# Projection phase of the attention kernel: the split-part staging ring, the start-up mask pipeline and the first unit's row maxima are rearranged

A Trainium2 kernel in raw Bass, reviewed for correctness before it was run.

## The reference

~~~python
import numpy as np
import jax
import jax.numpy as jnp
def _softmax(x, axis=-1):
    return jax.nn.softmax(x, axis=axis)
def _gelu(x):
    return jax.nn.gelu(x, approximate=True)
def _silu(x):
    return jax.nn.silu(x)
def _sigmoid(x):
    return jax.nn.sigmoid(x)
def _layernorm(x, axis=-1, eps=1e-05):
    m = jnp.mean(x, axis=axis, keepdims=True)
    v = jnp.var(x, axis=axis, keepdims=True)
    return (x - m) / jnp.sqrt(v + eps)
def _scatter_add(tgt, idx, src, axis=0):
    return tgt.at[idx].add(src)
def _segment_sum(src, seg, n):
    return jax.ops.segment_sum(src, seg, n)
kernel_name = 'mk_seq_postln_d1_jaxref_r8_9b6055'
def setup_inputs(seed: int=0):
    np.random.seed(seed)
    _w = jnp.asarray
    def _L0_attn_setup():
        import jax, jax.numpy as jnp
        import numpy as np
        import math
        NUM_HEADS = 16
        TPMS_WEIGHT = 0.3
        TWO_PI = 2.0 * math.pi
        def _tpms_mask(L, phase, threshold, temperature):
            pos = jnp.arange(L, dtype=jnp.float32) / L * TWO_PI
            pq = pos[None, :, None] + phase[:, 0][:, None, None]
            pk = pos[None, None, :] + phase[:, 1][:, None, None]
            pz = (pos[None, :, None] + pos[None, None, :]) * 0.5 + phase[:, 2][:, None, None]
            t = jax.lax.stop_gradient(threshold)
            val = jnp.sin(pq) * jnp.cos(pk) + jnp.sin(pk) * jnp.cos(pz) + jnp.sin(pz) * jnp.cos(pq) - t
            return jax.nn.sigmoid(val / (temperature + 1e-06))
        key = jax.random.key(seed)
        ks = jax.random.split(key, 8)
        B, L, H = (2, 256, 128)
        nh = NUM_HEADS
        std = 0.02
        x = jax.random.normal(ks[0], (B, L, H), dtype=jnp.float32)
        Wq = jax.random.normal(ks[1], (H, H), dtype=jnp.float32) * std
        Wk = jax.random.normal(ks[2], (H, H), dtype=jnp.float32) * std
        Wv = jax.random.normal(ks[3], (H, H), dtype=jnp.float32) * std
        Wo = jax.random.normal(ks[4], (H, H), dtype=jnp.float32) * std
        bq = jnp.zeros((H,), jnp.float32)
        bk = jnp.zeros((H,), jnp.float32)
        bv = jnp.zeros((H,), jnp.float32)
        bo = jnp.zeros((H,), jnp.float32)
        phase = jax.random.normal(ks[5], (nh, 3), dtype=jnp.float32) * 0.5
        threshold = jnp.array(0.0, jnp.float32)
        temperature = jnp.array(1.0, jnp.float32)
        return {'x': x, 'Wq': Wq, 'bq': bq, 'Wk': Wk, 'bk': bk, 'Wv': Wv, 'bv': bv, 'Wo': Wo, 'bo': bo, 'phase': phase, 'threshold': threshold, 'temperature': temperature}
    _L0_attn_in = _L0_attn_setup()
    def _L0_ffn_setup():
        import jax, jax.numpy as jnp
        import numpy as np
        NUM_EXPERTS = 8
        TOP_K = 2
        DIM = 128
        HIDDEN = 512
        B, S = (4, 256)
        key = jax.random.key(seed)
        ks = jax.random.split(key, 6)
        scale = 0.02
        x = jax.random.normal(ks[0], (B, S, DIM), dtype=jnp.float32)
        wg = jax.random.normal(ks[1], (NUM_EXPERTS, DIM), dtype=jnp.float32) * scale
        bg = jnp.zeros((NUM_EXPERTS,), dtype=jnp.float32)
        Wgate = jax.random.normal(ks[2], (NUM_EXPERTS, HIDDEN, DIM), dtype=jnp.float32) * scale
        Wup = jax.random.normal(ks[3], (NUM_EXPERTS, HIDDEN, DIM), dtype=jnp.float32) * scale
        Wdown = jax.random.normal(ks[4], (NUM_EXPERTS, DIM, HIDDEN), dtype=jnp.float32) * scale
        return {'x': x, 'wg': wg, 'bg': bg, 'Wgate': Wgate, 'Wup': Wup, 'Wdown': Wdown}
    _L0_ffn_in = _L0_ffn_setup()
    _d = {'L0_attn_x': _L0_attn_in['x'], 'L0_attn_Wq': _L0_attn_in['Wq'], 'L0_attn_bq': _L0_attn_in['bq'], 'L0_attn_Wk': _L0_attn_in['Wk'], 'L0_attn_bk': _L0_attn_in['bk'], 'L0_attn_Wv': _L0_attn_in['Wv'], 'L0_attn_bv': _L0_attn_in['bv'], 'L0_attn_Wo': _L0_attn_in['Wo'], 'L0_attn_bo': _L0_attn_in['bo'], 'L0_attn_phase': _L0_attn_in['phase'], 'L0_attn_threshold': _L0_attn_in['threshold'], 'L0_attn_temperature': _L0_attn_in['temperature'], 'L0_ffn_wg': _L0_ffn_in['wg'], 'L0_ffn_bg': _L0_ffn_in['bg'], 'L0_ffn_Wgate': _L0_ffn_in['Wgate'], 'L0_ffn_Wup': _L0_ffn_in['Wup'], 'L0_ffn_Wdown': _L0_ffn_in['Wdown']}
    _x0 = _d['L0_attn_x']
    _d['L0_attn_x'] = jax.random.normal(jax.random.fold_in(jax.random.key(seed), 1), (8, 512, 128), dtype=_x0.dtype)
    del _x0
    return _d
def reference(L0_attn_x, L0_attn_Wq, L0_attn_bq, L0_attn_Wk, L0_attn_bk, L0_attn_Wv, L0_attn_bv, L0_attn_Wo, L0_attn_bo, L0_attn_phase, L0_attn_threshold, L0_attn_temperature, L0_ffn_wg, L0_ffn_bg, L0_ffn_Wgate, L0_ffn_Wup, L0_ffn_Wdown):
    def _L0_attn_ref(x, Wq, bq, Wk, bk, Wv, bv, Wo, bo, phase, threshold, temperature):
        import jax, jax.numpy as jnp
        import numpy as np
        import math
        NUM_HEADS = 16
        TPMS_WEIGHT = 0.3
        TWO_PI = 2.0 * math.pi
        def _tpms_mask(L, phase, threshold, temperature):
            pos = jnp.arange(L, dtype=jnp.float32) / L * TWO_PI
            pq = pos[None, :, None] + phase[:, 0][:, None, None]
            pk = pos[None, None, :] + phase[:, 1][:, None, None]
            pz = (pos[None, :, None] + pos[None, None, :]) * 0.5 + phase[:, 2][:, None, None]
            t = jax.lax.stop_gradient(threshold)
            val = jnp.sin(pq) * jnp.cos(pk) + jnp.sin(pk) * jnp.cos(pz) + jnp.sin(pz) * jnp.cos(pq) - t
            return jax.nn.sigmoid(val / (temperature + 1e-06))
        B, L, H = x.shape
        nh = NUM_HEADS
        hd = H // nh
        scale = math.sqrt(hd)
        Q = (x @ Wq + bq).reshape(B, L, nh, hd).transpose(0, 2, 1, 3)
        K = (x @ Wk + bk).reshape(B, L, nh, hd).transpose(0, 2, 1, 3)
        V = (x @ Wv + bv).reshape(B, L, nh, hd).transpose(0, 2, 1, 3)
        scores = jnp.einsum('bhqd,bhkd->bhqk', Q, K) / scale
        mask = _tpms_mask(L, phase, threshold, temperature)
        scores = scores + TPMS_WEIGHT * jnp.log(mask + 1e-06)[None]
        attn = jax.nn.softmax(scores, axis=-1)
        out = jnp.einsum('bhqk,bhkd->bhqd', attn, V)
        out = out.transpose(0, 2, 1, 3).reshape(B, L, H)
        return out @ Wo + bo
    def _L0_ffn_ref(x, wg, bg, Wgate, Wup, Wdown):
        import jax, jax.numpy as jnp
        import numpy as np
        NUM_EXPERTS = 8
        TOP_K = 2
        DIM = 128
        HIDDEN = 512
        B, S = (4, 256)
        b, s, d = x.shape
        xf = x.reshape(-1, d)
        T = xf.shape[0]
        logits = xf @ wg.T + bg
        vals, idx = jax.lax.top_k(logits, TOP_K)
        masked = jnp.full_like(logits, -jnp.inf)
        rows = jnp.arange(T)[:, None]
        masked = masked.at[rows, idx].set(vals)
        weights = jax.nn.softmax(masked, axis=-1)
        out = jnp.zeros_like(xf)
        for e in range(NUM_EXPERTS):
            g = xf @ Wgate[e].T
            u = xf @ Wup[e].T
            h = g * jax.nn.sigmoid(g) * u
            out = out + h @ Wdown[e].T * weights[:, e:e + 1]
        return out.reshape(b, s, d)
    x = L0_attn_x
    x = _layernorm(x + _L0_attn_ref(x, L0_attn_Wq, L0_attn_bq, L0_attn_Wk, L0_attn_bk, L0_attn_Wv, L0_attn_bv, L0_attn_Wo, L0_attn_bo, L0_attn_phase, L0_attn_threshold, L0_attn_temperature), axis=-1)
    x = _layernorm(x + _L0_ffn_ref(x, L0_ffn_wg, L0_ffn_bg, L0_ffn_Wgate, L0_ffn_Wup, L0_ffn_Wdown), axis=-1)
    return x
_drawn_inputs = setup_inputs
def setup_inputs(seed=0):
    import zlib
    import numpy as np
    out = dict(_drawn_inputs(seed))
    spreads = {'L0_attn_bq': (0.0, 0.8),
     'L0_attn_bk': (0.0, 0.8),
     'L0_attn_bv': (0.0, 0.379),
     'L0_attn_bo': (0.0, 0.1),
     'L0_ffn_bg': (0.0, 0.8)}
    factors = {'L0_attn_Wq': 8.0,
     'L0_attn_Wk': 8.0,
     'L0_attn_Wv': 8.0,
     'L0_attn_Wo': 2.942,
     'L0_attn_phase': 8.0,
     'L0_ffn_wg': 8.0,
     'L0_ffn_Wgate': 6.833,
     'L0_ffn_Wup': 6.81,
     'L0_ffn_Wdown': 6.808}
    for name, (base, spread) in spreads.items():
        noise = np.random.default_rng([zlib.crc32(name.encode()), seed]).standard_normal(out[name].shape)
        drawn = base * np.exp(spread * noise) if base else spread * noise
        out[name] = jnp.asarray(drawn.astype(out[name].dtype))
    for name, factor in factors.items():
        out[name] = (out[name] * factor).astype(out[name].dtype)
    return out
~~~

## The kernel before

This version passed the check below.

Parts that the change does not touch are left out, as marked.

~~~python
import math
from contextlib import ExitStack
import numpy as np
import concourse.bass as bass
from concourse import mybir
F32 = mybir.dt.float32
BF16 = mybir.dt.bfloat16
F16 = mybir.dt.float16
I32 = mybir.dt.int32
U32 = mybir.dt.uint32
ALU = mybir.AluOpType
ACT = mybir.ActivationFunctionType
AX = mybir.AxisListType
P = 128
B, L, H = 8, 512, 128
T = B * L
NH, HD = 16, 8
NE, HID = 8, 512
NT = T // P
QB = 4
NU = NH * (B // QB)
KC = L // P
UC = QB * L
ROWS = 6 * HD
MROW = 64
NF = 5
QK_LOADS = 7 * 16
RING = 4
TW = 2 * P
ET = 2 * T // TW + NE
EB = ET * TW // P
XR = 4
AHEAD = 3
EW = (NE - 1) * HID + P
OG = 8
EARLY = {6: (0, 6), 7: (6, 16)}
POOL_Q, POOL_Q_END = 388, 160
YT = 4
SX, SW = 256.0, 64.0
C_COLS = 2 * P + 5 * 64 + NE + EB
EPS = 1e-5
TPMS = 0.3
TWO_PI = 2.0 * math.pi
C1 = 6.28125
C2 = TWO_PI - C1
MAGIC = 1.5 * 2.0 ** 23
def pool_queries(g, u):
    return POOL_Q_END if isinstance(g, int) and u >= NU - 2 else POOL_Q
# ... lines 49 to 56 left out
def build(nc, a, out):
    ctx = ExitStack()
    with ctx:
        def sb(name, shape, dt=F32):
            return ctx.enter_context(nc.sbuf_tensor(name, shape, dt))
        def sem(name):
            return ctx.enter_context(nc.semaphore(name))
        def dram(name, shape, dt=F32):
            return nc.dram_tensor(name, shape, dt, kind="Internal").ap()
        qk_dram = dram("qk_parts", (3, 2, P, T), BF16)
        f_dram = dram("mask_key_factors", (P, NF, 64))
        g_dram = dram("mask_query_factors", (P, NF, 64))
        o_dram = dram("head_outputs", (NH, HD + 1, T))
        x1_dram = dram("first_norm", (T, H))
        y_dram = dram("expert_rows", (2 * T + ET * TW, H))
        arena = sb("arena", [P, 16384])
        probs = [arena[:, 2048 * i:2048 * (i + 1)] for i in range(KC)]
        qs = [arena[:, 8192 + 1024 * i:8192 + 1024 * (i + 1)].bitcast(BF16) for i in range(RING)]
        ks = [arena[:, 12288 + 1024 * i:12288 + 1024 * (i + 1)].bitcast(BF16) for i in range(RING)]
        qkf = [arena[:, 1024 + 1024 * i:2048 + 1024 * i].rearrange("p (s t) -> p s t", s=2) for i in range(2)]
        qkr = [arena[:, 3072 + 1024 * i:4096 + 1024 * i].rearrange("p (s t) -> p s t", s=2) for i in range(2)]
        parts = [arena[:, 5120 + 1536 * i:6656 + 1536 * i].bitcast(BF16).rearrange(
            "p (n s t) -> p n s t", n=3, s=2) for i in range(2)]
        tok_tiles = lambda ap: ap.rearrange("p (t c) -> p t c", c=H)
        x1 = tok_tiles(arena[:, 0:NT * H])
        oT = [arena[:, 4096 + 512 * i:4608 + 512 * i] for i in range(2)]
        aT = [arena[:, 5120 + 512 * i:5632 + 512 * i] for i in range(2)]
        x1T = [arena[:, 6144 + 512 * i:6656 + 512 * i] for i in range(2)]
        wpart = [[arena[:, 7168 + 2048 * (2 * w + n):7168 + 2048 * (2 * w + n + 1)].bitcast(F16) for n in range(2)]
                 for w in range(2)]
        RC = 15360
        rconst = arena[:, RC:RC + P + EB + 2 * NT + 1]
        iota_p, spare_row = rconst[:, 0:P], rconst[:, P:P + EB]
        number1 = rconst[:, P + EB:P + EB + 2 * NT]
        partition = rconst[:, P + EB + 2 * NT:]
        RC += P + EB + 2 * NT + 1
        source, result = (arena[:, RC + EB * k:RC + EB * (k + 1)] for k in range(2))
        RC += 2 * EB
        place, tile_of, gatew = (arena[:, RC + 2 * NT * k:RC + 2 * NT * (k + 1)] for k in range(3))
        pos_i, pos_m, pos_d = (arena[:, RC + 2 * NT * k:RC + 2 * NT * (k + 1)].bitcast(I32) for k in range(3, 6))
        RC += 12 * NT
        gidx, sidx = ([arena[:, RC + 8 * k + 2 * i:RC + 8 * k + 2 * i + 2].bitcast(I32) for i in range(XR)]
                      for k in range(2))
        v_all = sb("v_all", [P, NH, NT, HD + 1])
# ... lines 101 to 117 left out
        l_buf = sb("l_buf", [P, 2, L])
        at_j = [arena[:, 4096 + 512 * i:4608 + 512 * i].bitcast(F16).rearrange("p (m j) -> p m j", m=OG)
                for i in range(3)]
        at_i = [arena[:, 5632 + 320 * i:5952 + 320 * i].bitcast(F16).rearrange("p (m i) -> p m i", m=OG)
                for i in range(3)]
        at_v = [part.bitcast(F16).rearrange("p (m v i) -> p m v i", m=OG, v=2)
                for part in [spare[:, 3400:4040]] + [e[:].rearrange("p i t -> p (i t)")[:, 0:640] for e in e_buf]]
        den, rden = e_buf[0][:, 0, :], e_buf[0][:, 1, :]
        l_flat = l_buf[:].rearrange("p i t -> p (i t)")
        yo = [l_flat[:, TW * i:TW * (i + 1)] for i in range(XR)]
        xT = [[e_buf[1][:, 0, P * (2 * i + n):P * (2 * i + n + 1)].bitcast(F16) for n in range(2)] for i in range(2)]
        fac = [sb(f"fac{i}", [NF, 2, 8, 64]) for i in range(2)]
        o_sb = [sb(f"o_sb{i}", [P, L]) for i in range(2)]
        xbo = sb("xbo", [P, NT, H])
        wgate = sb("wgate", [P, NE * HID])
        xb = [wgate[:, b * L:(b + 1) * L] for b in range(B)]
        wup = sb("wup", [P, NE * HID])
        wdown = sb("wdown", [P, NE * HID])
        z_all = tok_tiles(wgate[:])
        yg = [[tok_tiles(wup[:, YT * H * (2 * i + s):YT * H * (2 * i + s + 1)]) for s in range(2)] for i in range(4)]
        wqkvo = sb("wqkvo", [P, 4, H])
        bqs = sb("bqs", [P, 1])
        tmp1 = sb("tmp1", [P, 4])
        ang = sb("ang", [P, 3, 64])
        rnd = sb("rnd", [P, 3, 64])
        aby = sb("aby", [P, 3, 64])
        sn = sb("sn", [P, 3, 64])
        cs = sb("cs", [P, 3, 64])
        fk = sb("fk", [P, NF, 64])
        gq = sb("gq", [P, NF, 64])
        bias = sb("bias", [P, 5])
        cpack = sb("cpack", [P, C_COLS])
        ident, tri = cpack[:, 0:P], cpack[:, P:2 * P]
        pos = cpack[:, 2 * P:2 * P + 5 * 64].rearrange("p (k t) -> p k t", k=5)
        iota8, iotat = cpack[:, C_COLS - EB - NE:C_COLS - EB], cpack[:, C_COLS - EB:C_COLS]
        ipack = sb("ipack", [P, 3 + 2 + NE])
        ph, bqk, wr = ipack[:, 0:3], ipack[:, 3:5], ipack[:, 5:5 + NE]
        rows = sb("rows", [P, 2 * H + NE + 2])
        bvb, bob, bgb, tt = rows[:, 0:H], rows[:, H:2 * H], rows[:, 2 * H:2 * H + NE], rows[:, 2 * H + NE:]
        bias2 = sb("bias2", [P, 1])
        neg_max = sb("neg_max", [P, RING, 16])
        m_parts = sb("m_parts", [16, RING, 2, P], BF16)
        sd = sb("sd", [P, NT])
# ... lines 161 to 174 left out
        banks = [ctx.enter_context(nc.psum_tensor(f"bank{i}", [P, 1024], F32)) for i in range(4)]
        st = [banks[0], banks[1]]
        sm = [banks[2][:, 0:512], banks[2][:, 512:1024]]
        pv = banks[3][:, 0:512]
        misc = banks[3][:, 512:1024]
        names = """consts_loaded weights_loaded expert_w_loaded trig_ready sincos_ready
        factors_ready proj_ready v_ready evac_done v_used split_step split_done xbo_ready
        st_ready exp_done sm_ready sm_done mt_ready mt_used msub
        val_ready val_used clamp_done ln_done mask_ready
        v_cur_ready pv_step pv_evac pool_mul dve_mul pv_init x_tok_loaded p1_ready sp_turn pool_turn sel_loaded
        den_loaded rden_ready bc_ready aT_ready y_ready resid_ready stats_done mv_done sd_ready
        x1_ready x1_stored x1t_ready x1t_copied logit_ready edelta_ready rw_ready count_ready slots_ready
        tiles_ready top_ready lg_taken dlink zeroed
        route_loaded w_scaled w_split norm_ready place_ready tile_ready row_ready part_ready table_step y1_ready meta_ready
        xT_ready xhi_ready xlo_ready gu_ready silu_done h_ready down_done yo_ready
        z_ready z_stats sd2_ready out_ready stored f_stored """.split()
        S = {n: sem(n) for n in names}
        s2 = {n: [sem(f"{n}{i}") for i in range(k)] for n, k in
              (("x_loaded", B), ("parts_stored", 2), ("qk_loaded", 4), ("m_loaded", 4), ("fac_loaded", 2),
               ("o_stored", 2), ("oT_loaded", 2), ("xs_loaded", XR), ("yg_loaded", 4), ("y_scattered", XR))}
        shift = edp
        block = ctx.enter_context(nc.Block())
        def loop(eng, first, last, body, peel_last):
            body(first)
            with eng.Fori(first + 1, last - (1 if peel_last else 0)) as g:
                body(g)
            if peel_last:
                body(last - 1)
        @block.sync
        def _(sp):
            sp.dma_start(xb[0], a["xT"][:, 0:L]).then_inc(s2["x_loaded"][0], 16)
            for t, n in ((ipack, "ipack"), (cpack, "cpack")):
                sp.dma_start(t[:], a[n]).then_inc(S["consts_loaded"], 16)
            for b in range(2, B, 2):
                sp.dma_start(xb[b], a["xT"][:, b * L:(b + 1) * L]).then_inc(s2["x_loaded"][b], 16)
            sp.wait_ge(S["factors_ready"], 1)
            sp.dma_start(f_dram, fk[:]).then_inc(S["f_stored"], 16)
            sp.dma_start(g_dram, gq[:]).then_inc(S["f_stored"], 16)
            sp.wait_ge(S["f_stored"], 32)
            def load_fac(slot_, hv):
                for s, dr in ((0, f_dram), (1, g_dram)):
                    sp.dma_start(fac[slot_][:, s], dr[bass.ds(hv * 8, 8)].rearrange("c f t -> f c t")
                                 ).then_inc(s2["fac_loaded"][slot_], 16)
            def load_qk(r, head, q):
                at = 0
                for n in (3, 2, 1):
                    rows = slice(at * HD, (at + n) * HD)
                    sp.dma_start(qs[r][rows, :], qk_dram[3 - n, 0, bass.ds(head * HD, HD), q * UC:(q + 1) * UC]
                                 .unsqueeze(0).broadcast_to([n, HD, UC])).then_inc(s2["qk_loaded"][r], 16)
                    sp.dma_start(ks[r][rows, :], qk_dram[0:n, 1, bass.ds(head * HD, HD), q * UC:(q + 1) * UC]
                                 ).then_inc(s2["qk_loaded"][r], 16)
                    at += n
                sp.dma_start(qs[r][MROW:MROW + 2, :], ks[r][MROW + 2:MROW + 4, :]).then_inc(s2["qk_loaded"][r], 16)
            def store_max(r):
                for n in range(2):
                    sp.dma_start(qs[r][MROW + n:MROW + n + 1, :], m_parts[:, r, n, :]
                                 ).then_inc(s2["m_loaded"][r], 16)
            def store_o(par, head, q):
                for b in range(QB):
                    c = (q * QB + b) * L
                    sp.dma_start(o_dram[bass.ds(head, 1), :, c:c + L], o_sb[par][32 * b:32 * b + HD + 1, :]
                                 ).then_inc(s2["o_stored"][par], 16)
            def store_parts(b):
                sp.wait_ge(S["split_done"], b + 1)
                sp.dma_start(qk_dram[:, :, :, b * L:(b + 1) * L].rearrange("n s p t -> p n s t"),
                             parts[b % 2]).then_inc(s2["parts_stored"][b % 2], 16)
            load_fac(0, 0)
            load_fac(1, 1)
            sp.wait_ge(S["zeroed"], 2)
            for q in range(2):
                for b in range(4 * q, 4 * q + 4):
                    store_parts(b)
                for i in range(2):
                    sp.wait_ge(s2["parts_stored"][i], 16 * 2 * (q + 1))
                load_qk(q, 0, q)
            for q in range(2):
                load_qk(2 + q, 1, q)
            sp.wait_ge(S["mt_used"], 1)
            store_max(0)
            def attend(g):
                peeled = isinstance(g, int)
                for r in range(4):
                    u = 4 * g + r
                    lastg = peeled and g == NU // 4 - 1
                    if not (lastg and r == 3):
                        wait_alone(sp, S["sp_turn"], S["mt_used"], u + 2)
                        store_max((r + 1) % 4)
                    if peeled and g == 0:
                        if r < 3:
                            sp.dma_start(((wgate, wup, wdown)[r])[:], a[("Wgate", "Wup", "Wdown")[r]]
                                         ).then_inc(S["expert_w_loaded"], 16)
                        else:
# ... lines 267 to 312 left out
        def _(pe):
            mm = nc.tensor.matmul
            def project(b):
                i = b % 2
                pe.wait_ge(s2["x_loaded"][b], 16)
                wait(pe, S["evac_done"], b - 1)
                for s in range(2):
                    last = mm(st[i][:, s * L:(s + 1) * L], wqkvo[:, s, :], xb[b], start=True, stop=True)
                last.then_inc(S["proj_ready"], 1)
                wait(pe, S["v_used"], b - 1)
                for c in range(4):
                    last = mm(sm[i][:, c * P:(c + 1) * P], xb[b][:, c * P:(c + 1) * P], wqkvo[:, 2, :],
                              start=True, stop=True)
                last.then_inc(S["v_ready"], 1)
            def s_chunk(r, b, c, k):
                pe.wait_ge(S["sm_done"], k - 1) if not (isinstance(k, int) and k < 2) else None
                mm(sm[c % 2], qs[r][:, b * L + c * P:b * L + (c + 1) * P], ks[r][:, b * L:(b + 1) * L],
                   start=True, stop=True).then_inc(S["sm_ready"], 1)
            def turn_max(r, u):
                pe.wait_ge(S["sm_done"], 16 * (u + 1))
                nc.tensor.transpose(misc[0:16, 0:P], neg_max[:, r, :], ident).then_inc(S["mt_ready"], 1)
            def mask_arg(par, kc):
                mm(misc, fac[par][:, 0].rearrange("f c t -> f (c t)")[:, kc * P:(kc + 1) * P],
                   fac[par][:, 1].rearrange("f c t -> f (c t)"), start=True, stop=True
                   ).then_inc(S["val_ready"], 1)
            pe.wait_ge(S["weights_loaded"], 16)
            pe.wait_ge(S["pv_init"], 1)
            for b in range(B):
                if b == 4:
                    pe.wait_ge(s2["fac_loaded"][0], 32)
                if b == 6:
                    pe.wait_ge(s2["fac_loaded"][1], 32)
                if b in (4, 5, 6):
                    wait(pe, S["val_used"], 2 * (b - 4))
                    mask_arg((b - 4) // 2, 2 * (b - 4) % 4)
                project(b)
                if b in (4, 5, 6):
                    pe.wait_ge(S["val_used"], 2 * (b - 4) + 1)
                    mask_arg((b - 4) // 2, 2 * (b - 4) % 4 + 1)
                if b in EARLY:
                    if b == 6:
                        pe.wait_ge(s2["qk_loaded"][0], QK_LOADS)
                    for k in range(*EARLY[b]):
                        wait(pe, S["sm_done"], k)
                        mm(pv, qs[0][:, k * P:(k + 1) * P], ks[0][:, k // 4 * L:(k // 4 + 1) * L],
                           start=True, stop=True).then_inc(S["sm_ready"], 1)
            pe.wait_ge(S["evac_done"], B)
            pe.wait_ge(S["v_used"], B)
            pe.wait_ge(S["val_used"], 6)
            turn_max(0, 0)
            pe.wait_ge(s2["qk_loaded"][1], QK_LOADS)
            for k in range(16):
                s_chunk(1, k // 4, k % 4, 16 + k)
            def sums(par, kc, n, u):
                pe.wait_ge(S["pool_mul"], n + 1)
                pe.wait_ge(S["dve_mul"], n + 1)
                if kc == 0:
                    wait(pe, S["pv_evac"], u)
                hpar, q = par
                for b in range(QB):
                    last = mm(pv[32 * b:32 * b + HD + 1, :], v_cur[hpar][:, (q * QB + b) * KC + kc, :],
                              probs[kc][:, b * L:(b + 1) * L], start=(kc == 0), stop=(kc == KC - 1))
                last.then_inc(S["pv_step"], 1)
            def attend(g):
                peeled = isinstance(g, int)
                for r in range(4):
# ... lines 379 to 381 left out
                    for kc in range(KC):
                        n = 4 * u + kc
                        if kc == 0:
                            pe.wait_ge(s2["m_loaded"][r], 32 * (g + 1))
                            if not last_s:
                                pe.wait_ge(s2["qk_loaded"][r2], QK_LOADS * (g + (1 if r < 2 else 2)))
                        for half in range(2):
                            wait(pe, S["exp_done"], 2 * n + half - 1)
# ... lines 390 to 397 left out
                        if kc == 0 and not (peeled and u == NU - 1):
                            wait(pe, S["val_used"], 6 + 2 * u) if not (peeled and u > NU - 4) else None
                            turn_max((r + 1) % 4, u + 1)
                        if kc in (1, 2) and not (peeled and u + 3 >= NU):
                            if kc == 1:
                                pe.wait_ge(S["mt_used"], u + 2)
                                hv = (r + 3) // 2
                                pe.wait_ge(s2["fac_loaded"][hv % 2], 32 * (g + 1 + hv // 2))
                            else:
                                pe.wait_ge(S["val_used"], 6 + 2 * u + 1)
                            mask_arg(((r + 3) // 2) % 2, 2 * ((r + 3) % 2) + kc - 1)
                        if not last_s:
# ... lines 410 to 424 left out
            def spread(b):
                wait(pe, S["aT_ready"], b - 1)
                mm(st[b % 2][:, 0:L], sel[:, b, :], rden, start=True, stop=True).then_inc(S["bc_ready"], 1)
            def turn_x1(b):
                pe.wait_ge(S["x1_ready"], 4 * (b + 1))
# ... lines 430 to 464 left out
            mm(misc[:, 0:256], tri, av, start=True, stop=True)
            mm(misc[:, 256:512], ones[:], av, start=True, stop=True).then_inc(S["slots_ready"], 1)
            for k in range(2 * NT // OG):
                pe.wait_ge(S["place_ready"], k + 1)
# ... lines 469 to 508 left out
            def expert(g):
                peeled = isinstance(g, int)
                e = None
                for r in range(XR):
# ... lines 513 to 521 left out
                    down(0, i, e)
            loop(pe, 0, ET // XR, expert, True)
            down(1, ET - 1, expert_of(ET - 1))
        @block.scalar
        def _(act):
            A = nc.scalar.activation
            RS = 1.0 / math.sqrt(HD)
            for t, src, m in ((wqkvo, "W", "weights_loaded"), (rows, "rows", "consts_loaded")):
                src = a[src] if src == "W" else a[src].partition_broadcast(P)
                act.dma_start(t[:], src).then_inc(S[m], 16)
            for b in range(1, B, 2):
                act.dma_start(xb[b], a["xT"][:, b * L:(b + 1) * L]).then_inc(s2["x_loaded"][b], 16)
            act.wait_ge(S["trig_ready"], 1)
            A(sn[:], ang[:], ACT.Sin)
            A(cs[:], aby[:], ACT.Sin, bias=bias[:, 0:1], scale=-1.0).then_inc(S["sincos_ready"], 1)
            nc.scalar.preload_act_table_set("natural_log_exp_and_others")
            def project(b):
                i = b % 2
                act.wait_ge(S["proj_ready"], b + 1)
                wait(act, s2["parts_stored"][i], 16 * (b // 2))
                A(qkf[i][:, 0, :], st[i][:, 0:L], ACT.Identity, bias=bqs[:], scale=RS)
                A(parts[i][:, 0, 0, :], st[i][:, 0:L], ACT.Identity, bias=bqs[:], scale=RS)
                A(qkf[i][:, 1, :], st[i][:, L:2 * L], ACT.Identity, bias=bqk[:, 1:2])
                A(parts[i][:, 0, 1, :], st[i][:, L:2 * L], ACT.Identity, bias=bqk[:, 1:2]
                  ).then_inc(S["evac_done"], 1)
            def mask_exp(v, par, i):
                act.wait_ge(S["val_ready"], v + 1)
                A(e_buf[par][:, i, :], misc, ACT.Exp, bias=bias[:, 3:4], scale=bias[:, 2:3]
                  ).then_inc(S["val_used"], 1)
            def mask_step(w, par, k):
                if k == 0:
                    act.wait_ge(S["clamp_done"], w + 1)
                else:
                    act.wait_ge(S["ln_done"], 3 * w + k)
                func, bias_, scale = ((ACT.Ln, bias[:, 1:2], 1.0), (ACT.Exp, 0.0, -1.0), (ACT.Ln, bias[:, 4:5], 1.0))[k]
                A(e_buf[par][:], e_buf[par][:], func, bias=bias_, scale=scale).then_inc(S["ln_done"], 1)
            def mask_fin(w, par, hpar, pair):
                act.wait_ge(S["ln_done"], 3 * w + 3)
                A(mask[hpar][:, 2 * pair:2 * pair + 2, :], e_buf[par][:], ACT.Exp, scale=TPMS
                  ).then_inc(S["mask_ready"], 1)
            def take_v(head, par):
                nc.scalar.copy(v_cur[par][:], v_all[:, head]).then_inc(S["v_cur_ready"], 1)
            for b in range(B):
                if b == 6:
                    act.wait_ge(S["mask_ready"], 1)
                if b in (4, 5, 6):
                    mask_exp(2 * (b - 4), b % 2, 0)
                project(b)
                if b in (4, 5, 6):
                    mask_exp(2 * (b - 4) + 1, b % 2, 1)
                if b in (5, 6):
                    for k in range(3):
                        mask_step(b - 5, (b - 5) % 2, k)
                if b in (5, 6):
                    mask_fin(b - 5, (b - 5) % 2, 0, b - 5)
            act.wait_ge(S["v_used"], B)
            nc.scalar.copy(v_cur[0][:], v_all[:, 0]).then_inc(S["v_cur_ready"], 1)
            act.wait_ge(S["split_done"], B)
            for i in range(2):
                act.wait_ge(s2["parts_stored"][i], 16 * 4)
            def attend(g):
                peeled = isinstance(g, int)
                for r in range(4):
                    u = 4 * g + r
                    fill = not (peeled and u + 2 >= NU)
                    for kc in range(KC):
                        n = 4 * u + kc
                        wait(act, S["pv_step"], n - 3)
                        for half in range(2):
                            act.wait_ge(S["st_ready"], 2 * n + half + 1)
                            A(probs[kc][:, half * 1024:(half + 1) * 1024], st[half][:], ACT.Exp
                              ).then_inc(S["exp_done"], 1)
                            if kc == 2 and half == 0 and not (peeled and u == 0):
                                copy_sums(u - 1, (r + 1) % 2, g, r)
                            if kc == 0 and fill:
                                mask_step(u + 2, r % 2, half)
                            if kc == 1 and half == 0 and fill:
                                mask_step(u + 2, r % 2, 2)
                        if kc in (1, 2) and not (peeled and u + 3 >= NU):
                            mask_exp(6 + 2 * u + kc - 1, (r + 1) % 2, kc - 1)
                        if kc == 3 and fill:
                            hv = (r + 2) // 2
# ... lines 604 to 609 left out
            def copy_sums(u, par, g, r):
                act.wait_ge(S["pv_step"], 4 * (u + 1))
                wait(act, s2["o_stored"][par], 64 * (2 * g + (0 if r == 0 else (r - 1) // 2)) if r else 64 * (2 * g - 1))
                nc.scalar.copy(o_sb[par][:], pv).then_inc(S["pv_evac"], 1)
            loop(act, 0, NU // 4, attend, True)
            act.wait_ge(S["pv_step"], NU * KC)
            act.wait_ge(s2["o_stored"][1], 64 * (NU // 2 - 1))
            nc.scalar.copy(o_sb[1][:], pv).then_inc(S["pv_evac"], 1)
            act.wait_ge(S["expert_w_loaded"], 48)
            for w, wt in enumerate((wgate, wup)):
                nc.scalar.mul(wpart[w][0], wt[:], SW)
                nc.scalar.mul(wt[:], wt[:], SW).then_inc(S["w_scaled"], 1)
            for k in range(4):
                tiles = slice(8 * k, 8 * k + 8)
                act.wait_ge(S["mv_done"], k + 1)
                A(sd[:, tiles], mv[:, tiles, 1], ACT.Sqrt, bias=bias2[:]).then_inc(S["sd_ready"], 1)
                act.wait_ge(S["norm_ready"], k + 1)
                for t in range(8 * k, 8 * k + 8):
# ... lines 628 to 635 left out
            for k in range(2 * NT // OG):
                act.wait_ge(S["tile_ready"], k + 1)
                A(at_v[k % 3][:, :, 1, :], at_i[k % 3], ACT.Copy, scale=partition).then_inc(S["part_ready"], 1)
            yp = banks[3]
            def x_high(r, i):
# ... lines 641 to 648 left out
            def silu(h, i):
                act.wait_ge(S["gu_ready"], 2 * i + h + 1)
                wait(act, S["h_ready"], 2 * i + h - 1)
                A(sg[h], banks[h][:, 0:512], ACT.Silu, scale=1.0 / (SX * SW)).then_inc(S["silu_done"], 1)
            def expert(g):
                peeled = isinstance(g, int)
# ... lines 655 to 664 left out
            for k in range(NT // YT):
                tiles = slice(YT * k, YT * (k + 1))
                act.wait_ge(S["z_stats"], k + 1)
                A(sd[:, tiles], mv[:, tiles, 1], ACT.Sqrt, bias=bias2[:]).then_inc(S["sd2_ready"], 1)
                act.wait_ge(S["norm_ready"], 4 + k + 1)
                for t in range(YT * k, YT * (k + 1)):
                    A(z_all[:, t, :], z_all[:, t, :], ACT.Identity, bias=shift[:, t:t + 1], scale=rstd[:, t:t + 1]
                      ).then_inc(S["out_ready"], 1)
        @block.gpsimd
        def _(pool):
            for i in range(RING):
                nc.gpsimd.memset(arena[:, 8192 + 1024 * i:8192 + 1024 * (i + 1)], 0.0)
                last = nc.gpsimd.memset(arena[:, 12288 + 1024 * i:12288 + 1024 * (i + 1)], 0.0)
            last.then_inc(S["zeroed"], 1)
            pool.wait_ge(S["zeroed"], 1)
            for i in range(RING):
                last = nc.gpsimd.memset(ks[i][MROW:MROW + 2, :], 1.0)
            last.then_inc(S["zeroed"], 1)
            pool.wait_ge(S["zeroed"], 2)
            pool.wait_ge(S["consts_loaded"], 48)
            for b in range(B):
                pool.wait_ge(S["p1_ready"], b + 1)
                nc.gpsimd.tensor_tensor(parts[b % 2][:, 2], qkr[b % 2], parts[b % 2][:, 1], ALU.subtract
                                        ).then_inc(S["split_done"], 1)
            def attend(g):
                for r in range(4):
                    q1 = pool_queries(g, 4 * g + r)
                    for kc in range(KC):
                        n = 4 * (4 * g + r) + kc
                        pool.wait_ge(S["exp_done"], 2 * n + 2)
                        pool.wait_ge(S["mask_ready"], 2 * (2 * g + r // 2) + kc // 2 + 1)
                        pb = probs[kc].rearrange("p (b t) -> p b t", b=QB)[:, :, 0:q1]
                        nc.gpsimd.tensor_tensor(
                            pb, pb, mask[r // 2][:, kc, 0:q1].unsqueeze(1).broadcast_to([P, QB, q1]), ALU.mult
                        ).then_inc(S["pool_mul"], 1)
            loop(pool, 0, NU // 4, attend, True)
            pool.wait_ge(S["x_tok_loaded"], 16)
            for b in range(B):
                xbb = xbo[:, 4 * b:4 * b + 4, :]
                nc.gpsimd.tensor_tensor(xbb, xbb, bob.unsqueeze(1).broadcast_to([P, 4, H]), ALU.add
                                        ).then_inc(S["xbo_ready"], 1)
            for w, wt in enumerate((wgate, wup)):
                pool.wait_ge(S["w_scaled"], w + 1)
                nc.gpsimd.tensor_tensor(wpart[w][1], wt[:], wpart[w][0], ALU.subtract).then_inc(S["w_split"], 1)
            def gather(r, i):
                wait_alone(pool, S["pool_turn"], S["meta_ready"], i + 1)
# ... lines 711 to 751 left out
        def _(dve):
            V = nc.vector
# ... lines 754 to 763 left out
            V.memset(v_all[:, :, :, HD], 1.0)
            V.memset(pv, 0.0).then_inc(S["pv_init"], 1)
            dve.wait_ge(S["consts_loaded"], 48)
            link(V.tensor_scalar(tmp1[:, 0:1], tt[:, 1:2], 1e-6, None, ALU.add))
# ... lines 768 to 792 left out
            V.tensor_copy(fk[:, 4, :], sbb)
            V.tensor_tensor(gq[:, 4, :], cs[:, 2, :], cs[:, 0, :], ALU.mult).then_inc(S["factors_ready"], 1)
            def project(b):
                i = b % 2
                dve.wait_ge(S["v_ready"], b + 1)
                V.tensor_tensor(
                    v_all[:, :, 4 * b:4 * b + 4, 0:HD].rearrange("p h c d -> p c h d"),
                    sm[i].rearrange("p (c h d) -> p c h d", c=4, h=NH),
                    bvb.rearrange("p (h d) -> p h d", h=NH).unsqueeze(1).broadcast_to([P, 4, NH, HD]),
                    ALU.add).then_inc(S["v_used"], 1)
                dve.wait_ge(S["evac_done"], b + 1)
                wait(dve, S["split_done"], b - 1)
                V.tensor_tensor(qkr[i], qkf[i], parts[i][:, 0], ALU.subtract).then_inc(S["split_step"], 1)
                dve.wait_ge(S["split_step"], b + 1)
                V.tensor_copy(parts[i][:, 1], qkr[i]).then_inc(S["p1_ready"], 1)
            def row_max(r, c16, k):
                dve.wait_ge(S["sm_ready"], k + 1)
                V.tensor_reduce(neg_max[:, r, c16:c16 + 1], sm[c16 % 2], AX.X, ALU.max, negate=True
                                ).then_inc(S["sm_done"], 1)
            def split_max(r, u):
                dve.wait_ge(S["mt_ready"], u + 1)
                V.tensor_copy(m_parts[:, r, 0, :], misc[0:16, 0:P]).then_inc(S["msub"], 1)
                dve.wait_ge(S["msub"], u + 1)
                V.tensor_tensor(m_parts[:, r, 1, :], misc[0:16, 0:P], m_parts[:, r, 0, :], ALU.subtract
                                ).then_inc(S["mt_used"], 1)
            def clamp(w, par):
                dve.wait_ge(S["val_used"], 2 * w + 2)
                V.tensor_scalar(e_buf[par][:], e_buf[par][:], 1e18, None, ALU.min).then_inc(S["clamp_done"], 1)
            for b in range(B):
                project(b)
                if b in (4, 5, 6):
                    clamp(b - 4, b % 2)
                if b in EARLY:
                    for k in range(*EARLY[b]):
                        dve.wait_ge(S["sm_ready"], k + 1)
                        V.tensor_reduce(neg_max[:, 0, k:k + 1], pv, AX.X, ALU.max, negate=True).then_inc(S["sm_done"], 1)
            split_max(0, 0)
            for k in range(16, 32):
                row_max(1, k % 16, k)
            def apply_mask(kc, n, hpar, mr, q0):
                dve.wait_ge(S["exp_done"], 2 * n + 2)
                dve.wait_ge(S["mask_ready"], mr)
                pb = probs[kc].rearrange("p (b t) -> p b t", b=QB)[:, :, q0:]
                V.tensor_tensor(pb, pb, mask[hpar][:, kc, q0:].unsqueeze(1).broadcast_to([P, QB, L - q0]), ALU.mult
                                ).then_inc(S["dve_mul"], 1)
            def attend(g):
                peeled = isinstance(g, int)
                for r in range(4):
                    u = 4 * g + r
                    for kc in range(KC):
                        n = 4 * u + kc
                        if not (peeled and u >= NU - 2):
                            for c in range(2):
                                row_max((r + 2) % 4, 4 * kc + c, 16 * (u + 2) + 4 * kc + c)
                        if kc == 0 and not (peeled and u == NU - 1):
                            split_max((r + 1) % 4, u + 1)
# ... lines 849 to 892 left out
            for b in range(B):
# ... lines 894 to 896 left out
                wait(dve, S["y_ready"], b - 1)
                V.tensor_tensor(aT[i], st[i][:, 0:L], oT[i], ALU.mult).then_inc(S["aT_ready"], 1)
                if b:
                    residual(b - 1)
# ... lines 901 to 913 left out
            dve.wait_ge(S["top_ready"], 4)
            V.tensor_tensor(dlt[:], mx[:, :, 1], mx[:, :, 0], ALU.subtract).then_inc(S["rw_ready"], 1)
            link(V.tensor_copy(ixf[:], ix[:, :, 0:2]))
            for s in range(2):
# ... lines 918 to 1020 left out
def launch_arrays(x, Wq, bq, Wk, bk, Wv, bv, Wo, bo, phase, threshold, temperature, wg, bg, Wgate, Wup, Wdown):
# ... lines 1022 to 1026 left out
    pos = np.tile(pos, (NH, 1, 1))
# ... lines 1028 to 1032 left out
    return {
# ... lines 1034 to 1041 left out
        "cpack": c(np.concatenate([np.eye(P, dtype=f), np.triu(np.ones((P, P), f), 1), pos.reshape(P, 5 * 64),
                                   np.tile(np.arange(NE, dtype=f), (P, 1)), np.tile(np.arange(EB, dtype=f), (P, 1))],
                                  1)),
        "c_route": c(np.concatenate([np.tile(np.arange(P, dtype=f), (P, 1)), empty,
                                     np.tile(np.arange(1, 2 * NT + 1, dtype=f), (P, 1)),
                                     np.arange(P, dtype=f)[:, None]], 1)),
    }
def kernel(**inputs):
# ... lines 1050 to 1055 left out
    for name, arr in arrays.items():
        feeds[f"in_{name}"] = arr
        aps[name] = nc.dram_tensor(f"in_{name}", arr.shape, mybir.dt.from_np(arr.dtype), kind="ExternalInput").ap()
    out = nc.dram_tensor("out", (T, H), F32, kind="ExternalOutput").ap()
# ... lines 1060 to 1063 left out
~~~

## The change

The staging ring for the bf16 split parts of Q and K grows from two slots to four, with the two new slots in `wup`, which is idle until the expert weights arrive. The projection of a batch then waits for a store issued four batches earlier instead of two. The three start-up mask steps move one batch later, to batches 5, 6 and 7. The first unit's score chunks leave the `pv` bank and run after the projections through the ordinary `s_chunk` and `row_max` path.

~~~diff
--- before.py
+++ after.py
@@ -32,9 +32,8 @@
 XR = 4
 AHEAD = 3
 EW = (NE - 1) * HID + P
 OG = 8
-EARLY = {6: (0, 6), 7: (6, 16)}
 POOL_Q, POOL_Q_END = 388, 160
 YT = 4
 SX, SW = 256.0, 64.0
 C_COLS = 2 * P + 5 * 64 + NE + EB
@@ -74,10 +73,8 @@
         qs = [arena[:, 8192 + 1024 * i:8192 + 1024 * (i + 1)].bitcast(BF16) for i in range(RING)]
         ks = [arena[:, 12288 + 1024 * i:12288 + 1024 * (i + 1)].bitcast(BF16) for i in range(RING)]
         qkf = [arena[:, 1024 + 1024 * i:2048 + 1024 * i].rearrange("p (s t) -> p s t", s=2) for i in range(2)]
         qkr = [arena[:, 3072 + 1024 * i:4096 + 1024 * i].rearrange("p (s t) -> p s t", s=2) for i in range(2)]
-        parts = [arena[:, 5120 + 1536 * i:6656 + 1536 * i].bitcast(BF16).rearrange(
-            "p (n s t) -> p n s t", n=3, s=2) for i in range(2)]
         tok_tiles = lambda ap: ap.rearrange("p (t c) -> p t c", c=H)
         x1 = tok_tiles(arena[:, 0:NT * H])
         oT = [arena[:, 4096 + 512 * i:4608 + 512 * i] for i in range(2)]
         aT = [arena[:, 5120 + 512 * i:5632 + 512 * i] for i in range(2)]
@@ -132,8 +129,10 @@
         wgate = sb("wgate", [P, NE * HID])
         xb = [wgate[:, b * L:(b + 1) * L] for b in range(B)]
         wup = sb("wup", [P, NE * HID])
         wdown = sb("wdown", [P, NE * HID])
+        parts = [part.bitcast(BF16).rearrange("p (n s t) -> p n s t", n=3, s=2) for part in
+                 (arena[:, 5120:6656], arena[:, 6656:8192], wup[:, 0:1536], wup[:, 1536:3072])]
         z_all = tok_tiles(wgate[:])
         yg = [[tok_tiles(wup[:, YT * H * (2 * i + s):YT * H * (2 * i + s + 1)]) for s in range(2)] for i in range(4)]
         wqkvo = sb("wqkvo", [P, 4, H])
         bqs = sb("bqs", [P, 1])
@@ -189,9 +188,9 @@
         xT_ready xhi_ready xlo_ready gu_ready silu_done h_ready down_done yo_ready
         z_ready z_stats sd2_ready out_ready stored f_stored """.split()
         S = {n: sem(n) for n in names}
         s2 = {n: [sem(f"{n}{i}") for i in range(k)] for n, k in
-              (("x_loaded", B), ("parts_stored", 2), ("qk_loaded", 4), ("m_loaded", 4), ("fac_loaded", 2),
+              (("x_loaded", B), ("parts_stored", 4), ("qk_loaded", 4), ("m_loaded", 4), ("fac_loaded", 2),
                ("o_stored", 2), ("oT_loaded", 2), ("xs_loaded", XR), ("yg_loaded", 4), ("y_scattered", XR))}
         shift = edp
         block = ctx.enter_context(nc.Block())
         def loop(eng, first, last, body, peel_last):
@@ -236,17 +235,17 @@
                                  ).then_inc(s2["o_stored"][par], 16)
             def store_parts(b):
                 sp.wait_ge(S["split_done"], b + 1)
                 sp.dma_start(qk_dram[:, :, :, b * L:(b + 1) * L].rearrange("n s p t -> p n s t"),
-                             parts[b % 2]).then_inc(s2["parts_stored"][b % 2], 16)
+                             parts[b % 4]).then_inc(s2["parts_stored"][b % 4], 16)
             load_fac(0, 0)
             load_fac(1, 1)
             sp.wait_ge(S["zeroed"], 2)
             for q in range(2):
                 for b in range(4 * q, 4 * q + 4):
                     store_parts(b)
-                for i in range(2):
-                    sp.wait_ge(s2["parts_stored"][i], 16 * 2 * (q + 1))
+                for i in range(4):
+                    sp.wait_ge(s2["parts_stored"][i], 16 * (q + 1))
                 load_qk(q, 0, q)
             for q in range(2):
                 load_qk(2 + q, 1, q)
             sp.wait_ge(S["mt_used"], 1)
@@ -337,28 +336,23 @@
                    ).then_inc(S["val_ready"], 1)
             pe.wait_ge(S["weights_loaded"], 16)
             pe.wait_ge(S["pv_init"], 1)
             for b in range(B):
-                if b == 4:
-                    pe.wait_ge(s2["fac_loaded"][0], 32)
-                if b == 6:
-                    pe.wait_ge(s2["fac_loaded"][1], 32)
-                if b in (4, 5, 6):
-                    wait(pe, S["val_used"], 2 * (b - 4))
-                    mask_arg((b - 4) // 2, 2 * (b - 4) % 4)
+                if b >= 5:
+                    w = b - 5
+                    if w != 1:
+                        pe.wait_ge(s2["fac_loaded"][w // 2], 32)
+                    wait(pe, S["val_used"], 2 * w)
+                    mask_arg(w // 2, 2 * w % 4)
                 project(b)
-                if b in (4, 5, 6):
-                    pe.wait_ge(S["val_used"], 2 * (b - 4) + 1)
-                    mask_arg((b - 4) // 2, 2 * (b - 4) % 4 + 1)
-                if b in EARLY:
-                    if b == 6:
-                        pe.wait_ge(s2["qk_loaded"][0], QK_LOADS)
-                    for k in range(*EARLY[b]):
-                        wait(pe, S["sm_done"], k)
-                        mm(pv, qs[0][:, k * P:(k + 1) * P], ks[0][:, k // 4 * L:(k // 4 + 1) * L],
-                           start=True, stop=True).then_inc(S["sm_ready"], 1)
+                if b >= 5:
+                    pe.wait_ge(S["val_used"], 2 * w + 1)
+                    mask_arg(w // 2, 2 * w % 4 + 1)
             pe.wait_ge(S["evac_done"], B)
             pe.wait_ge(S["v_used"], B)
+            pe.wait_ge(s2["qk_loaded"][0], QK_LOADS)
+            for k in range(16):
+                s_chunk(0, k // 4, k % 4, k)
             pe.wait_ge(S["val_used"], 6)
             turn_max(0, 0)
             pe.wait_ge(s2["qk_loaded"][1], QK_LOADS)
             for k in range(16):
@@ -537,13 +531,14 @@
             nc.scalar.preload_act_table_set("natural_log_exp_and_others")
             def project(b):
                 i = b % 2
                 act.wait_ge(S["proj_ready"], b + 1)
-                wait(act, s2["parts_stored"][i], 16 * (b // 2))
+                wait(act, s2["parts_stored"][b % 4], 16 * (b // 4))
+                wait(act, S["split_step"], b - 1)
                 A(qkf[i][:, 0, :], st[i][:, 0:L], ACT.Identity, bias=bqs[:], scale=RS)
-                A(parts[i][:, 0, 0, :], st[i][:, 0:L], ACT.Identity, bias=bqs[:], scale=RS)
+                A(parts[b % 4][:, 0, 0, :], st[i][:, 0:L], ACT.Identity, bias=bqs[:], scale=RS)
                 A(qkf[i][:, 1, :], st[i][:, L:2 * L], ACT.Identity, bias=bqk[:, 1:2])
-                A(parts[i][:, 0, 1, :], st[i][:, L:2 * L], ACT.Identity, bias=bqk[:, 1:2]
+                A(parts[b % 4][:, 0, 1, :], st[i][:, L:2 * L], ACT.Identity, bias=bqk[:, 1:2]
                   ).then_inc(S["evac_done"], 1)
             def mask_exp(v, par, i):
                 act.wait_ge(S["val_ready"], v + 1)
                 A(e_buf[par][:, i, :], misc, ACT.Exp, bias=bias[:, 3:4], scale=bias[:, 2:3]
@@ -561,25 +556,25 @@
                   ).then_inc(S["mask_ready"], 1)
             def take_v(head, par):
                 nc.scalar.copy(v_cur[par][:], v_all[:, head]).then_inc(S["v_cur_ready"], 1)
             for b in range(B):
-                if b == 6:
+                w = b - 5
+                if b == 7:
                     act.wait_ge(S["mask_ready"], 1)
-                if b in (4, 5, 6):
-                    mask_exp(2 * (b - 4), b % 2, 0)
+                if b >= 5:
+                    mask_exp(2 * w, w % 2, 0)
                 project(b)
-                if b in (4, 5, 6):
-                    mask_exp(2 * (b - 4) + 1, b % 2, 1)
-                if b in (5, 6):
+                if b >= 5:
+                    mask_exp(2 * w + 1, w % 2, 1)
+                if b in (6, 7):
                     for k in range(3):
-                        mask_step(b - 5, (b - 5) % 2, k)
-                if b in (5, 6):
-                    mask_fin(b - 5, (b - 5) % 2, 0, b - 5)
+                        mask_step(b - 6, b % 2, k)
+                    mask_fin(b - 6, b % 2, 0, b - 6)
             act.wait_ge(S["v_used"], B)
             nc.scalar.copy(v_cur[0][:], v_all[:, 0]).then_inc(S["v_cur_ready"], 1)
             act.wait_ge(S["split_done"], B)
-            for i in range(2):
-                act.wait_ge(s2["parts_stored"][i], 16 * 4)
+            for i in range(4):
+                act.wait_ge(s2["parts_stored"][i], 16 * 2)
             def attend(g):
                 peeled = isinstance(g, int)
                 for r in range(4):
                     u = 4 * g + r
@@ -683,9 +678,9 @@
             pool.wait_ge(S["zeroed"], 2)
             pool.wait_ge(S["consts_loaded"], 48)
             for b in range(B):
                 pool.wait_ge(S["p1_ready"], b + 1)
-                nc.gpsimd.tensor_tensor(parts[b % 2][:, 2], qkr[b % 2], parts[b % 2][:, 1], ALU.subtract
+                nc.gpsimd.tensor_tensor(parts[b % 4][:, 2], qkr[b % 2], parts[b % 4][:, 1], ALU.subtract
                                         ).then_inc(S["split_done"], 1)
             def attend(g):
                 for r in range(4):
                     q1 = pool_queries(g, 4 * g + r)
@@ -801,11 +796,11 @@
                     bvb.rearrange("p (h d) -> p h d", h=NH).unsqueeze(1).broadcast_to([P, 4, NH, HD]),
                     ALU.add).then_inc(S["v_used"], 1)
                 dve.wait_ge(S["evac_done"], b + 1)
                 wait(dve, S["split_done"], b - 1)
-                V.tensor_tensor(qkr[i], qkf[i], parts[i][:, 0], ALU.subtract).then_inc(S["split_step"], 1)
+                V.tensor_tensor(qkr[i], qkf[i], parts[b % 4][:, 0], ALU.subtract).then_inc(S["split_step"], 1)
                 dve.wait_ge(S["split_step"], b + 1)
-                V.tensor_copy(parts[i][:, 1], qkr[i]).then_inc(S["p1_ready"], 1)
+                V.tensor_copy(parts[b % 4][:, 1], qkr[i]).then_inc(S["p1_ready"], 1)
             def row_max(r, c16, k):
                 dve.wait_ge(S["sm_ready"], k + 1)
                 V.tensor_reduce(neg_max[:, r, c16:c16 + 1], sm[c16 % 2], AX.X, ALU.max, negate=True
                                 ).then_inc(S["sm_done"], 1)
@@ -819,14 +814,12 @@
                 dve.wait_ge(S["val_used"], 2 * w + 2)
                 V.tensor_scalar(e_buf[par][:], e_buf[par][:], 1e18, None, ALU.min).then_inc(S["clamp_done"], 1)
             for b in range(B):
                 project(b)
-                if b in (4, 5, 6):
-                    clamp(b - 4, b % 2)
-                if b in EARLY:
-                    for k in range(*EARLY[b]):
-                        dve.wait_ge(S["sm_ready"], k + 1)
-                        V.tensor_reduce(neg_max[:, 0, k:k + 1], pv, AX.X, ALU.max, negate=True).then_inc(S["sm_done"], 1)
+                if b >= 5:
+                    clamp(b - 5, (b - 5) % 2)
+            for k in range(16):
+                row_max(0, k, k)
             split_max(0, 0)
             for k in range(16, 32):
                 row_max(1, k % 16, k)
             def apply_mask(kc, n, hpar, mr, q0):
~~~

## The check

The check is the build for the chip, then a run in the instruction-level simulator with its race detector on. The run must end, and the outputs must be finite and agree with the reference within bounds. The ways it can end:

A. it passes
B. a data race: two accesses to the same memory (SBUF, PSUM or DRAM) that nothing orders, a PSUM bank conflict among them
C. a semaphore race: a wait that different increments can meet, or an increment or clear that is not ordered with a wait and can change what the wait sees
D. deadlock or hang: instructions wait on each other for ever, whether the build finds the cycle, the simulator stops, or the run times out
E. NaN or inf turns up in an output or on the way
F. wrong values: finite, but they differ from the reference by more than the check allows
G. a read of memory that was never written or still holds another tile's data, or an access out of bounds
H. the build refuses the kernel: no space, an operand or instruction that the hardware rules do not allow, or a check of the builder such as low-precision accumulation
I. the chip stops the program with an error

## The review, before the run

**Staging slots.** Slot `b % 4` is written by ACT (part 0), DVE (part 1) and GpSimd (part 2), then read by SP's store. Reuse comes at b = 4..7. ACT waits `parts_stored[b % 4]` for `16 * (b // 4)` = 16, which only the store of b-4 can supply. SP issues the second store to any slot only after seeing all four semaphores at 16, so no two DMAs share a count in flight. DVE writes part 1 after `evac_done` b+1 and GpSimd writes part 2 after `p1_ready`, so both inherit ACT's wait. The final waits are `16 * (q + 1)` = 32 on SP and `16 * 2` on ACT, matching two stores per slot.

**qkf and qkr.** These keep two slots, and the old two-batch store wait had also protected `qkf`. The new `wait(act, S["split_step"], b - 1)` replaces that protection. At b = 2 it needs 1, the DVE subtract of batch 0, which is the last reader of `qkf[0]`. `qkr` keeps `wait(dve, S["split_done"], b - 1)`, which covers GpSimd's read.

**wup overlay.** Slots 2 and 3 take columns 0:3072. 1536 fp32 words are 3072 bf16 values, equal to 3·2·512. SP overwrites `wup` in `attend(0)` at r = 1, after it has waited 32 on every `parts_stored`. Those stores followed `split_done`, which follows all three writers through `p1_ready` and `evac_done`. Slots 0 and 1 lie under `probs`; ACT waits `split_done` B and all four stores before its first `probs` write.

**Mask pipeline.** With w = b-5, PE issues mask arguments 2w and 2w+1 around `project(b)`, each gated by `val_used` 2w and 2w+1. `fac_loaded` is awaited for w = 0 and 2, covering both slots. ACT's buffer is `w % 2`; the steps at b = 6 and 7 use w = b-6 with parity `b % 2`, which agree. `e_buf[0]` is rewritten at b = 7 after `mask_ready` 1, issued at the end of b = 6. `clamp(w)` follows DVE `project(w + 5)` and waits 2w+2.

**mask_fin(1) to mask_exp(6).** `mask_fin(1)` now sits after `project(7)`, and `attend` next writes `e_buf[1]` in `mask_exp(6, 1, 0)`. Before that, `mask_step(2, 0, 1)` waits `ln_done` 7. That count comes from an ACT instruction later than `mask_fin(1)`, so the read is finished.

**Deadlock.** ACT at b = 6 waits `clamp_done` 1. That needs DVE `project(5)` and `val_used` 2, both produced without anything later from ACT. ACT at b = 7 waits `clamp_done` 2, which needs `evac_done` 7 and `val_used` 4, already issued. PE's `val_used` 5 after `project(7)` comes from `mask_exp(4)`, placed before ACT's `project(7)`. SP's first `load_qk` depends only on stores 0..3. No cycle appears.

**First unit's maxima.** PE waits `v_used` B before `s_chunk(0, ...)` reuses the `sm` banks. Chunk k waits `sm_done` k-1, which frees the bank used by chunk k-2. `row_max(0, k, k)` reads `sm[k % 2]`, the same bank as `sm[c % 2]` with c = k % 4. The counts are 16, as the removed 6 + 10 were, so the following `16 + k` series still starts correctly. The query slice `b*L + c*P` equals k·128.

**pv.** It is no longer overwritten with full score chunks. `V.memset(pv, 0.0)` still initialises all 128 partitions and PE waits `pv_init`, so `copy_sums` reads zeros outside the 9-row outputs. The Trainium skill's page on PSUM says a first matmul clears written bits, not data, so those zeros survive.

**misc.** `turn_max(0, 0)` waits `sm_done` 16 and `val_used` 6, after ACT's last mask read.

**Build.** The semaphore total is about 122, and no SBUF tensor is added. `EARLY` has no visible user left, and `parts` is now defined after `wup`.

The least trusted place is the `wup` overlay, because a few unshown lines could alias it or use `parts` before its new definition. Nothing in the visible code suggests either.

Chances: A 0.93, B 0.025, C 0.01, D 0.01, E 0.003, F 0.007, G 0.005, H 0.008, I 0.002.

Forecast: A.

## The result

The version passed the check.

## Which parts matter

Each of these was run through the same check:

- the change without its part at lines 240 to 248 (from `parts[b % 2]).then_inc(s2["parts_stored"][b % 2], 16)`) of the kernel before: failed with a data race ("RaceCondition: Single-core race (core 0) / READ(arena) without proper synchronization with prior op WRITE(arena) which is Activation instruction #26, but this READ is only synchronized with Activation instructions through #20. The current op is SDMA packets on HWDGE queue of SP (qSPDynamicHW) engines 0,1,2,3,4,5,6,7,8,9,10,11,12,13,14,15 (#14 on engine 0). / Prior Instruction I-4457 : ACT Activation out=[dt.bfloat16@arena_set+10240:[[32768, 128], [1, 512]]] in=[dt.float32@bank0_set:[[1024, 128], [1, 512]], dt.float32@bqs_set:[[1, 128], [1, 1]], 0.3535533")

## Why

The version holds because each storage area that lost an old ordering kept or gained a wait with the right count.

**Staging slots, and the run that decides.** The split parts now live in `parts[b % 4]`, and SP's store must name that slot and signal that slot's semaphore.
- ACT reuses a slot after `wait(act, s2["parts_stored"][b % 4], 16 * (b // 4))`. At b = 4 that is 16 on semaphore 0, which only store 0 supplies.
- The second store to any slot comes after SP has seen all four semaphores at 16 (`16 * (q + 1)` with q = 0), so no count mixes two stores.

The run without SP's part keeps `parts[b % 2]` and failed with a data race.
- The write that the message names has bf16 offset 10240, which is fp32 column 5120, the start of slot 0.
- It is ACT #26, while the read is ordered only through #20. Six activations are the four of `project(3)` and the first two of `project(4)`; the second writes `parts[0][:, 0, 0, :]`. No mask activation falls between, since those begin at b = 5. So #20 ends `project(2)`.
- The reader is therefore store 2. It waits `split_done` 3 and, in that mixture, reads slot 0. ACT's wait at b = 4 is met by store 0 alone.

Slot 0 does not hold batch 2, so that store would also have sent wrong data as batch 2's, but the race is what stopped the run.

**`qkf`, still two slots.** The old store wait, two batches back, also ordered ACT's rewrite of `qkf` after DVE's read. With four slots it no longer does: at b = 2 and 3 the new count is 0.
- `wait(act, S["split_step"], b - 1)` takes over. At b = 2 it needs 1, the subtract of batch 0, the last reader of `qkf[0]`.
- Without it, `evac_done` 1 would let PE compute batch 2 and ACT overwrite `qkf[0]` before that subtract (not run).
- `qkr` keeps `wait(dve, S["split_done"], b - 1)`.

**Slots inside `wup`.** The expert load into `wup` is on SP, in `attend(0)` at r = 1. SP has by then waited for 32 on all four semaphores. Covering only two semaphores in that loop would leave slots 2 and 3 unordered against the load by these waits (not run).

**Mask steps one batch later.** The buffer is `w % 2` with w = b - 5, and the steps at b = 6 and 7 use w = b - 6 with parity `b % 2`. Both give 0 for mask pair 0 and 1 for pair 1. ACT's `mask_ready` wait moved with the reuse to b = 7, where `mask_exp(4, 0, 0)` rewrites `e_buf[0]`. Left at b = 6 it would wait for `mask_fin(0)`, which comes later on the same engine, and ACT would hang (not run).

**First unit's maxima in `sm`.** PE waits `v_used` B before `s_chunk(0, ...)`, so DVE has finished with `sm` from the V projection. `s_chunk` passes no `sm_done` wait for k = 0 and 1, so that wait alone protects those two chunks. Sixteen chunks and sixteen `row_max` calls keep the total at 16, the value `turn_max(0, 0)` and the `16 + k` series expect. The removed pieces were 6 + 10.

**Not settled.** Only one part was run without. The need for the `split_step` wait, the moved mask waits and the `v_used` order is read from the code. No time was shown, so whether four slots shorten the phase is open.

## On a chip

The pass says nothing of speed, and no chip run is shown. The Trainium skill's page "PSUM — Partial Sum Buffer" says that two engines accessing one bank and quadrant at the same time raise an error on the chip. By the code, `v_ready`, `v_used`, `sm_ready` and `sm_done` keep PE and DVE apart in `sm`, but that was exercised only in the simulator.

## The review in hindsight

The forecast of A was right. Two steps decided it. The review followed each slot's store semaphore by number: 16 at b = 4, supplied only by the store of b - 4, and 32 at the end on both SP and ACT. The run without SP's part confirms that SP's side of this pairing is needed.

The second step was noticing that "the old two-batch store wait had also protected `qkf`". It then checked that `split_step` of 1 at b = 2 is the last read of `qkf[0]`. A reader who checks only the enlarged ring misses that second duty.

The mask parities, the deadlock chain and the semaphore total of about 122 also stand when recounted. It named the `wup` overlay as the place of least trust, because left-out lines might alias it; the pass bears out that nothing there conflicted. No real flaw shows.

## What to carry to other kernels

When a ring of buffers grows, change the slot index, the semaphore index and the awaited counts together on every engine that uses them, the DMA issuer included. The run with SP left on `b % 2` raced on the first reused slot. Then ask what else the old, shorter wait ordered: for a neighbouring buffer that did not grow, check that some other wait, counted to its last reader, still orders its reuse.
